# A change to a kernel

A Trainium2 kernel in raw Bass. Each change is traced through the code before it is run; then its result is given, and at the end why.

## The inputs

From the reference program:

~~~python
kernel_name = 'mk_vit_tower_d2_tok_img768_r4_accd10'
~~~

The reference program's inputs, by name, type and shape:

~~~text
x: float32 [4, 3, 224, 224]
L0_tok_conv_w: float32 [192, 3, 4, 4]
L0_tok_conv_b: float32 [192]
L0_tok_k_w: float32 [96, 192]
L0_tok_k_b: float32 [96]
L0_tok_v_w: float32 [96, 192]
L0_tok_v_b: float32 [96]
L0_tok_q_w: float32 [96, 192]
L0_tok_q_b: float32 [96]
L0_tok_proj_w: float32 [192, 96]
L0_tok_proj_b: float32 [192]
L0_attn_Wq: float32 [192, 64]
L0_attn_Wk: float32 [192, 64]
L0_attn_Wv: float32 [192, 192]
L0_attn_Wf: float32 [192, 64]
L0_attn_bf: float32 [64]
L0_attn_Wo: float32 [192, 192]
L0_attn_gamma: float32 [192]
L0_attn_beta: float32 [192]
L0_ffn_w1: float32 [192, 96]
L0_ffn_b1: float32 [96]
L0_ffn_w2: float32 [96, 8]
L0_ffn_b2: float32 [8]
L0_ffn_down_w: float32 [8, 192, 256]
L0_ffn_down_b: float32 [8, 256]
L0_ffn_up_w: float32 [8, 256, 192]
L0_ffn_gamma: float32 [192]
L0_ffn_beta: float32 [192]
L1_attn_w_qkv: float32 [576, 192]
L1_attn_w_proj: float32 [192, 192]
L1_attn_b_proj: float32 [192]
L1_ffn_w_in: float32 [1024, 192]
L1_ffn_g_in: float32 [192]
L1_ffn_w_out: float32 [192, 512]
L1_ffn_g_out: float32 [512]
~~~

## The kernel

This version passes the check below. Parts that the changes do not touch are left out, as marked.

~~~python
from contextlib import ExitStack
import concourse.bass as bass
from concourse import mybir
F32 = mybir.dt.float32
F32R = mybir.dt.float32r
BF16 = mybir.dt.bfloat16
U32 = mybir.dt.uint32
I32 = mybir.dt.int32
ACT = mybir.ActivationFunctionType
ALU = mybir.AluOpType
AX = mybir.AxisListType
B = 4
TOK = 3136
D = 192
KC = 96
T = 112
TPI = TOK // T
NT = B * TPI
CH = 448
TPC = CH // T
CPI = TOK // CH
NC = B * CPI
X1 = 49
LO = 64
XS = LO + X1
KT = 25
KEYS_A = 1600
KEYS_B = TOK - KEYS_A
HALF = 1664
BLOCKS = KEYS_B // 512
REST = KEYS_A - KEYS_B
UNITS = 2 * BLOCKS * TPC + 1
ZMIN = -13.815509557963773
SHIFT_SLOT = 11
PROJECT_SLOTS = (2, 4)
Y_SLOT = 7
REST_UNIT = 18
SLOTS = 13
E = 8
HID = 256
REGION = TOK * B + CH
NTILE = 2 * TOK * B // CH + E - 1
ROWS = E * REGION + (E - 1) * CH
def allocator(nc, ctx, held=None):
    def sb(name, shape, dt=F32):
        return ctx.enter_context(nc.sbuf_tensor(name, shape, dt))
    def ps(name, shape, dt=F32):
        return ctx.enter_context(nc.psum_tensor(name, shape, dt))
    def sem(name):
        s = ctx.enter_context(nc.semaphore(name))
        if held is not None:
            held.append(s)
        return s
    return sb, ps, sem
def mixer_phase(nc, ins, h, bns, eye, held):
    with ExitStack() as ctx:
        sb, ps, sem = allocator(nc, ctx, held)
        conv = sb("conv", [KC, 2, X1])
        wqkv = sb("wqkv", [KC, 3, 2, 96])
        bqkv = sb("bqkv", [1, 3, 96])
        projT = sb("projT", [96, D + 1])
        projb = sb("projb", [1, D + 1])
        e48 = sb("e48", [1, 128])
        wT = sb("wT", [96, 3, 128])
        A2 = sb("A2", [X1, XS])
        W2 = sb("W2", [128, D + 1])
        eyer = sb("eyer", [T, T], F32R)
        xq = sb("xq", [X1, TOK])
        x32 = sb("x32", [XS, HALF])
        xh = [sb(f"xh_{i}", [XS, HALF], F32R) for i in range(2)]
        xl = [sb(f"xl_{i}", [XS, HALF], F32R) for i in range(2)]
        xkey = [sb(f"xkey_{i}", [128, KT, LO]) for i in range(2)]
        ynext = sb("ynext", [XS, CH])
        y32 = sb("y32", [XS, CH])
        ysum = sb("ysum", [XS, CH])
        yh1 = sb("yh1", [XS, CH], F32R)
        yh = sb("yh", [XS, CH], F32R)
        yl = sb("yl", [XS, CH], F32R)
        pmax = sb("pmax", [T, TPC, 2 * BLOCKS + 1])
        negmax = sb("negmax", [T, TPC, XS], F32R)
        prob = [sb(f"prob{i}", [128, 2, CH]) for i in range(3)]
        oT = sb("oT", [128, CH])
        rden = sb("rden", [T, TPC, 1])
        pscore = [ps(f"pscore{i}", [128, 2, 512]) for i in range(2)]
        ppre = [ps(f"ppre{i}", [T, 512]) for i in range(2)]
        pout = ps("pout", [128, 512])
        pmisc = ps("pmisc", [128, 512])
        w_in = sem("w_in")
        x_in = sem("x_in")
        key_in = [sem(f"key_in{i}") for i in range(2)]
        xq_in = sem("xq_in")
        y_hi = sem("y_hi")
        y_kept = sem("y_kept")
        zeroed = sem("zeroed")
        x_split = sem("x_split")
        fold_mm = sem("fold_mm")
        folded = sem("folded")
        y_mm = sem("y_mm")
        y_out = sem("y_out")
        pre_mm = sem("pre_mm")
        pre_max = sem("pre_max")
        max_ready = sem("max_ready")
        shift_mm = sem("shift_mm")
        y_shifted = sem("y_shifted")
        scores = sem("scores")
        exped = sem("exped")
        pv = sem("pv")
        o_out = sem("o_out")
        proj_mm = sem("proj_mm")
        proj_out = sem("proj_out")
        dvec = sem("dvec")
        proj_rden = sem("proj_rden")
# ... lines 113 to 118 stand in the diff
            sp.dma_start(conv[:], ins["conv"]).then_inc(w_in, 16)
            sp.dma_start(wqkv[:], ins["wqkv"]).then_inc(w_in, 16)
            sp.dma_start(bqkv[:], ins["bqkv"]).then_inc(w_in, 16)
            sp.dma_start(projT[:], ins["projT"]).then_inc(w_in, 16)
# ... lines 123 to 128 stand in the diff
                else:
                    sp.wait_ge(x_split, 2 * b)
                sp.dma_start(x32[0:X1, 0:KEYS_A], ins["xT"][b][:, 0:KEYS_A]).then_inc(x_in, 16)
                sp.dma_start(x32[LO:XS, 0:KEYS_B], ins["xT"][b][:, KEYS_A:TOK]).then_inc(x_in, 16)
                if b >= 2:
                    sp.wait_ge(pv, SLOTS * CPI * (b - 1))
# ... lines 135 to 141 stand in the diff
            nc.gpsimd.memset(negmax[:].bitcast(F32), 0.0).then_inc(zeroed, 1)
            nc.gpsimd.memset(wT[:], 0.0).then_inc(zeroed, 1)
            pool.wait_ge(zeroed, 3)
            nc.gpsimd.memset(A2[:], 0.0).then_inc(zeroed, 1)
            pool.wait_ge(zeroed, 4)
            def split(b):
                pool.wait_ge(x_in, 32 * (b + 1))
                if b >= 2:
                    pool.wait_ge(pv, SLOTS * CPI * (b - 1))
                nc.gpsimd.tensor_copy(xh[b % 2][:], x32[:]).then_inc(x_split, 1)
                pool.wait_ge(x_split, 2 * b + 1)
                nc.gpsimd.tensor_tensor(xl[b % 2][:], x32[:], xh[b % 2][:].bitcast(F32),
                                        ALU.subtract).then_inc(x_split, 1)
            for g in range(NC):
                pool.wait_ge(y_out, g + 1)
                if g:
                    pool.wait_ge(pre_max, g * UNITS)
                nc.gpsimd.tensor_copy(yh1[:], ynext[:]).then_inc(y_hi, 1)
                if g:
                    pool.wait_ge(y_shifted, 2 * g)
                nc.gpsimd.tensor_copy(y32[:], ynext[:]).then_inc(y_kept, 1)
                if g % CPI == 3 and g // CPI + 1 < B:
                    split(g // CPI + 1)
        @block.scalar
        def _(act):
            def slots(g):
                for j in range(SLOTS):
                    act.wait_ge(scores, g * SLOTS + j + 1)
                    if j >= 3:
                        act.wait_ge(pv, g * SLOTS + j - 2)
                    elif j == 0 and not (isinstance(g, int) and g == 0):
                        act.wait_ge(pv, g * SLOTS)
                    if j < SLOTS - 1:
                        nc.scalar.activation(prob[j % 3][:, :, :], pscore[j % 2][:, :, 0:CH],
                                             ACT.Exp).then_inc(exped, 1)
                    else:
                        nc.scalar.activation(prob[j % 3][:, 0, :], pscore[j % 2][:, 0, 0:CH],
                                             ACT.Exp).then_inc(exped, 1)
                act.wait_ge(pv, (g + 1) * SLOTS)
                if not (isinstance(g, int) and g == 0):
                    act.wait_ge(proj_mm, 2 * g)
                nc.scalar.copy(oT[:], pout[:, 0:CH]).then_inc(o_out, 1)
            act.wait_ge(x_in, 32)
            nc.scalar.copy(xh[0][:], x32[:]).then_inc(x_split, 1)
            nc.scalar.preload_act_table(ACT.Exp)
            slots(0)
            with act.Fori(1, NC) as g:
                slots(g)
        @block.tensor
        def _(pe):
            pe.wait_ge(w_in, 16 * 7)
            for i in range(3):
                for c in range(2):
                    pe.matmul(pmisc[0:96, i * 64:i * 64 + X1], wqkv[:, i, c, :], conv[:, c, :],
                              start=(c == 0), stop=False)
                pe.matmul(pmisc[0:96, i * 64:i * 64 + X1], bqkv[:, i, :], e48[:, 0:X1],
                          start=False, stop=True).then_inc(fold_mm, 1)
            pe.wait_ge(folded, 5)
            pe.matmul(ppre[0][0:X1, 0:XS], wT[:, 0, 0:X1], wT[:, 1, 0:XS], start=True, stop=True).then_inc(fold_mm, 1)
            pe.matmul(pout[:, 0:D + 1], wT[:, 2, :], projT[:], start=True, stop=False)
            pe.matmul(pout[:, 0:D + 1], e48[:], projb[:], start=False, stop=True).then_inc(fold_mm, 1)
            pe.wait_ge(folded, 8)
# ... lines 204 to 221 stand in the diff
            def shift(g):
                pe.wait_ge(max_ready, g + 1)
                for q in range(TPC):
                    mm = pe.matmul(pmisc[0:XS, q * T:(q + 1) * T], negmax[:, q, :], eyer[:],
                                   start=True, stop=True)
                mm.then_inc(shift_mm, 1)
            def slot_scores(g, b, j, half, passes=(0, 0, 0), run=lambda half: half):
                if j >= 2:
                    pe.wait_ge(exped, g * SLOTS + j - 1)
                elif j == 0:
                    pe.wait_ge(exped, g * SLOTS)
                keys = slice(j * 128, (j + 1) * 128)
                for n, (x, y) in enumerate(((xh, yh), (xl, yh), (xh, yl))):
                    if n != 1 and passes[n // 2]:
                        half = run(half)
                    if j == 0 and n == 0:
                        pe.wait_ge(y_shifted, 2 * g + 1)
                    if j == 0 and n == 2:
                        pe.wait_ge(y_shifted, 2 * g + 2)
                    for i in (1 - half, half) if j < SLOTS - 1 else (0,):
                        rows = slice(i * LO, i * LO + X1)
                        mm = pe.matmul(pscore[j % 2][:, i, 0:CH], x[b % 2][rows, keys], y[rows], start=(n == 0),
                                       stop=(n == 2), tile_position=(i * LO, 0))
                mm.then_inc(scores, 1)
                if passes[2]:
                    half = run(half)
                return half
            def slot_pv(g, b, j):
                pe.wait_ge(exped, g * SLOTS + j + 1)
                if j == 0:
                    pe.wait_ge(o_out, g)
                if j < SLOTS - 1:
                    for i in range(2):
                        mm = pe.matmul(pout[i * LO:(i + 1) * LO, 0:CH], xkey[b % 2][:, 2 * j + i, :],
                                       prob[j % 3][:, i, :], start=(j == 0), stop=(i == 1 and j == SLOTS - 2),
                                       tile_position=(0, i * LO))
                else:
                    mm = pe.matmul(pout[0:LO, 0:CH], xkey[b % 2][:, 2 * j, :], prob[j % 3][:, 0, :],
                                   start=False, stop=True, tile_position=(0, 0))
                mm.then_inc(pv, 1)
            def project(g, r):
                for i in range(2):
                    q = 2 * r + i
                    mm = pe.matmul(pmisc[0:T, i * (D + 1):(i + 1) * (D + 1)], oT[:, q * T:(q + 1) * T], W2[:],
                                   start=True, stop=True, skip_group_check=True)
                mm.then_inc(proj_mm, 1)
            def chunk(g, b, nxt, after, first=False):
                todo = list(range(UNITS)) if nxt is not None else []
                def first_pass(half):
                    if not todo:
                        return half
                    u = todo.pop(0)
                    first_scores(g + 1, nxt[0], u)
                    return units[u][1]
                if nxt is not None:
                    pe.wait_ge(y_hi, g + 2)
                    if nxt[0] != b:
                        pe.wait_ge(x_split, 2 * (nxt[0] + 1))
                        pe.wait_ge(key_in[nxt[0] % 2], 16 * (nxt[0] // 2 + 1))
                half = slot_scores(g, b, 0, 1, (1, 1, 0), first_pass)
                for j in range(SLOTS):
                    if j < SLOTS - 1:
                        passes = (j < SHIFT_SLOT, j < SHIFT_SLOT, j == Y_SLOT)
                        half = slot_scores(g, b, j + 1, half, passes, first_pass)
                    if j in PROJECT_SLOTS and not first:
                        if j == PROJECT_SLOTS[0]:
                            pe.wait_ge(o_out, g)
                        else:
                            pe.wait_ge(proj_out, 4 * g - 2)
# ... lines 291 to 297 stand in the diff
                    if j == SHIFT_SLOT and nxt is not None:
                        if after is not None:
                            pe.wait_ge(y_out, g + 3)
                        elif not first:
# ... lines 302 to 316 stand in the diff
                chunk(b * CPI, b, (b, 1), (b, 2), first=(b == 0))
                with pe.Fori(1, CPI - 2) as c:
                    chunk(b * CPI + c, b, (b, c + 1), (b, c + 2))
                more = b + 1 < B
                chunk(b * CPI + CPI - 2, b, (b, CPI - 1), (b + 1, 0) if more else None)
                chunk(b * CPI + CPI - 1, b, (b + 1, 0) if more else None, (b + 1, 1) if more else None)
            pe.wait_ge(o_out, NC)
            pe.wait_ge(proj_out, 4 * NC - 4)
            project(NC - 1, 0)
            pe.wait_ge(proj_out, 4 * NC - 2)
            project(NC - 1, 1)
        @block.vector
        def _(dve):
            dve.wait_ge(w_in, 16 * 7)
            nc.vector.tensor_copy(eyer[:], eye[0:T, 0:T]).then_inc(folded, 1)
            dve.wait_ge(zeroed, 4)
            dve.wait_ge(fold_mm, 3)
            nc.vector.tensor_scalar(wT[:, 0, 0:X1], pmisc[0:96, 0:X1], 96 ** -0.5, None,
                                    ALU.mult).then_inc(folded, 1)
            nc.vector.tensor_copy(wT[:, 1:3, 0:X1],
                                  pmisc[0:96, 64:192].rearrange("p (i c) -> p i c", i=2)[:, :, 0:X1]).then_inc(folded, 1)
            nc.vector.tensor_copy(wT[:, 1, LO:XS], pmisc[0:96, 64:64 + X1]).then_inc(folded, 1)
            nc.vector.tensor_copy(wT[:, 2, LO:XS], pmisc[0:96, 128:128 + X1]).then_inc(folded, 1)
            dve.wait_ge(fold_mm, 5)
# ... lines 341 to 362 stand in the diff
                    nc.vector.tensor_reduce(negmax[:, :, X1 - 1:XS:LO],
                                            pmax[:].unsqueeze(2).broadcast_to([T, TPC, 2, 2 * BLOCKS + 1]),
                                            AX.X, ALU.max, negate=True).then_inc(max_ready, 1)
            def shift_y(g, first=False):
                dve.wait_ge(shift_mm, g + 1)
                dve.wait_ge(y_kept, g + 1)
                nc.vector.tensor_tensor(ysum[:], y32[:], pmisc[0:XS, 0:CH], ALU.add).then_inc(dvec, 1)
                dve.wait_ge(dvec, g + 1)
                if not first:
                    dve.wait_ge(scores, g * SLOTS)
                nc.vector.tensor_copy(yh[:], ysum[:]).then_inc(y_shifted, 1)
                dve.wait_ge(y_shifted, 2 * g + 1)
                nc.vector.tensor_tensor(yl[:], ysum[:], yh[:].bitcast(F32), ALU.subtract).then_inc(y_shifted, 1)
            def take_projected(g, r):
                dve.wait_ge(proj_mm, 2 * g + r + 1)
                two = pmisc[0:T, 0:2 * (D + 1)].rearrange("p (i c) -> p i c", i=2)
                nc.vector.reciprocal(rden[:, 2 * r:2 * r + 2, :], two[:, :, D:D + 1]).then_inc(proj_rden, 1)
                dve.wait_ge(proj_rden, 2 * g + r + 1)
                for i in range(2):
                    nc.vector.tensor_scalar(h[:, g * TPC + 2 * r + i, :], two[:, i, 0:D], rden[:, 2 * r + i, :], None,
                                            ALU.mult).then_inc(proj_out, 1)
            def take_stats(g):
                for q in range(TPC):
                    nc.vector.bn_stats(bns[:, g * TPC + q, :], h[:, g * TPC + q, :]).then_inc(stat_out, 1)
            def chunk(g, first=False, last=False, enter=True):
                if not last:
                    for u in range(UNITS):
                        if not first and u in (8, 12):
                            take_projected(g - 1, (8, 12).index(u))
                        if not first and u == 16:
                            dve.wait_ge(proj_out, 4 * g)
                        if enter and u == 19:
                            take_y(g + 2)
                        take_max(g + 1, u)
                        if not first and u == 16:
                            take_stats(g - 1)
                    shift_y(g + 1)
                else:
                    take_projected(g - 1, 0)
                    take_projected(g - 1, 1)
# ... lines 403 to 411 stand in the diff
                chunk(g)
            chunk(NC - 2, enter=False)
            chunk(NC - 1, last=True)
            take_projected(NC - 1, 0)
            take_projected(NC - 1, 1)
            dve.wait_ge(proj_out, 4 * NC)
            take_stats(NC - 1)
def inverse_root(nc, dve, link, out, var, root, t):
    link(nc.vector.reciprocal(root, root))
    link(nc.vector.tensor_tensor(t, root, root, ALU.mult))
    link(nc.vector.tensor_tensor(t, t, var, ALU.mult))
    link(nc.vector.tensor_scalar(t, t, -0.5, 1.5, ALU.mult, ALU.add))
    return nc.vector.tensor_tensor(out, root, t, ALU.mult)
def finish_stats(nc, name, bns, mean, rstd, vtok, eps, held=(), own=None):
    with ExitStack() as ctx:
        sb, ps, sem = allocator(nc, ctx, own)
        dif = sb(f"dif_{name}", [T, NT])
        var = sb(f"var_{name}", [T, NT])
        root = sb(f"root_{name}", [T, NT])
        done = sem(f"stats_{name}")
        ready = sem(f"var_{name}_ready")
        rooted = sem(f"root_{name}_ready")
        block = ctx.enter_context(nc.Block())
        if held:
            @block.sync
            def _(sp):
                for s in held:
                    sp.sem_clear(s)
        @block.scalar
        def _(act):
            nc.scalar.preload_act_table(ACT.Sqrt)
            act.wait_ge(ready, 1)
            nc.scalar.activation(root[:], var[:], ACT.Sqrt).then_inc(rooted, 1)
        @block.vector
        def _(dve):
            nc.vector.tensor_tensor(mean[:], bns[:, :, 1], bns[:, :, 4], ALU.add).then_inc(done, 1)
            nc.vector.tensor_tensor(dif[:], bns[:, :, 1], bns[:, :, 4], ALU.subtract).then_inc(done, 1)
            nc.vector.tensor_tensor(var[:], bns[:, :, 2], bns[:, :, 5], ALU.add).then_inc(done, 1)
            dve.wait_ge(done, 3)
            nc.vector.tensor_scalar(mean[:], mean[:], 0.5, None, ALU.mult).then_inc(done, 1)
            nc.vector.scalar_tensor_tensor(dif[:], dif[:], D / 4, dif[:], ALU.mult, ALU.mult).then_inc(done, 1)
            dve.wait_ge(done, 5)
            nc.vector.tensor_tensor(var[:], var[:], dif[:], ALU.add).then_inc(done, 1)
            dve.wait_ge(done, 6)
            nc.vector.tensor_scalar(vtok[:], var[:], 1.0 / D, None, ALU.mult).then_inc(done, 1)
            dve.wait_ge(done, 7)
            nc.vector.tensor_scalar(var[:], vtok[:], eps, None, ALU.add).then_inc(ready, 1)
            count = [7]
            def link(ins):
                count[0] = count[0] + 1
                ins.then_inc(done, 1)
                dve.wait_ge(done, count[0])
            dve.wait_ge(ready, 1)
            dve.wait_ge(rooted, 1)
            inverse_root(nc, dve, link, rstd[:], var[:], root[:], dif[:])
def retention_phase(nc, ins, h, bns, mean, rstd, eye, held):
    M = 64
    V1 = D + 1
    with ExitStack() as ctx:
        sb, ps, sem = allocator(nc, ctx, held)
        wqk = sb("wqk", [KC, 2, 128])
        wff = sb("wff", [KC, 2, 128])
        bff = sb("bff", [128, 1])
        wv = sb("wv", [KC, 2, D])
        wo = sb("wo", [KC, 2, D])
        betb = sb("betb", [KC, 2, T])
        brow = sb("brow2", [T, D])
        spare = sb("spare2", [T, 1])
        gam = sb("gam", [KC, 2])
        bet = sb("bet", [KC, 2])
        sgn = sb("sgn", [128, 1])
        mask = sb("mask", [T, T])
        ones = sb("ones_scan", [128, CH])
        eps5 = sb("eps5", [T, TPC])
        mhalf = sb("mhalf4", [T, TPC])
        xn = sb("xn2", [T, TPC, D])
        xT = sb("xT2", [KC, 2, CH])
        gate = sb("gate2", [128, CH])
        elu = sb("elu2", [128, CH])
        cum = sb("cum2", [128, CH])
# ... lines 492 to 517 left out
        block = ctx.enter_context(nc.Block())
# ... lines 519 to 525 left out
        def _(pool):
# ... lines 527 to 531 left out
            def chunk(g, first=False):
                if not first:
# ... lines 534 to 538 left out
            chunk(0, first=True)
# ... lines 540 to 542 left out
        def _(pe):
# ... lines 544 to 559 left out
            def project(g):
                pe.wait_ge(S["xT_out"], g + 1)
                for dst, w, done in ((pff, wff, "ff_mm"), (pqk, wqk, "qk_mm")):
                    for c in range(2):
                        mm = pe.matmul(dst[:, 0:CH], w[:, c, :], xT[:, c, :], start=(c == 0), stop=(c == 1))
                    mm.then_inc(S[done], 1)
            def values(g, first=False):
                if not first:
                    pe.wait_ge(S["hh_out"], g)
                for q in range(TPC):
                    for c in range(2):
                        mm = pe.matmul(pvo[:, q // 2, (q % 2) * V1:(q % 2) * V1 + D], xT[:, c, q * T:(q + 1) * T],
# ... lines 572 to 583 left out
            def attend(g, reset, first):
                if not first:
# ... lines 586 to 617 left out
            def chunk(g, reset=False, first=False, last=False):
# ... lines 619 to 621 left out
                attend(g, reset, first)
# ... lines 623 to 630 left out
            values(0, first=True)
            chunk(0, reset=True, first=True)
# ... lines 633 to 643 left out
        def _(act):
# ... lines 645 to 649 left out
            def gate_and_values(g, first=False):
# ... lines 651 to 656 left out
                if not first:
# ... lines 658 to 677 left out
            gate_and_values(0, first=True)
# ... lines 679 to 682 left out
        def _(dve):
# ... lines 684 to 698 left out
            def normalise(g):
                for q in range(TPC):
                    t = g * TPC + q
                    ts = nc.vector.tensor_scalar(xn[:, q, :], h[:, t, :], mean[:, bass.ds(t, 1)], rstd[:, bass.ds(t, 1)],
                                                 ALU.subtract, ALU.mult)
                ts.then_inc(S["xn_ready"], 1)
            def take_x(g):
                dve.wait_ge(S["xtr_mm"], g + 1)
                nc.vector.tensor_copy(xT[:, :, :], ptr[:, :, 0:CH]).then_inc(S["xT_out"], 1)
# ... lines 708 to 738 left out
            def scan(g, reset, sums=None):
                dve.wait_ge(S["gate_out"], 2 * g + 2)
                nc.vector.tensor_tensor_scan(cum[:], ones[:], gate[:], 0.0 if reset else tail[:],
                                             ALU.mult, ALU.subtract).then_inc(S["dvec"], 1)
# ... lines 743 to 771 left out
            def chunk(g, reset_next=False, first=False, last=False, enter=True):
                if not first:
# ... lines 774 to 779 left out
                if not first:
# ... lines 781 to 783 left out
                if not first:
# ... lines 785 to 805 left out
            chunk(0, first=True)
# ... lines 807 to 823 left out
        sb, ps, sem = allocator(nc, ctx)
# ... lines 825 to 841 left out
def route_phase(nc, ins, h, mean, rstd, eye, weights, gate, slot, shift, tile_e, tile_r, rows_in):
    down, uph, upl = weights
    G3 = 3
    with ExitStack() as ctx:
        sb, ps, sem = allocator(nc, ctx)
# ... lines 847 to 851 left out
        before = sb("before3", [T, T])
# ... lines 853 to 868 left out
        which = sb("which3", [T, TPC, E], U32)
# ... lines 870 to 877 left out
        more = sb("more3", [T, E, TOK * B // CH])
        need = sb("need3", [T, E])
        cumul = sb("cumul3", [T, E])
        bound = sb("bound3", [T, TOK * B // CH])
# ... lines 882 to 896 left out
        block = ctx.enter_context(nc.Block())
# ... lines 898 to 900 left out
        pieces += [(down[:, :, half, :], down[:, :, 2 + half, :],
                    stage[:, half, :].rearrange("p (e d) -> p e d", e=E)) for half in range(2)]
        pieces += [(uph[:, half * E:(half + 1) * E].rearrange("p e d -> p (e d)"),
                    upl[:, half * E:(half + 1) * E].rearrange("p e d -> p (e d)"),
                    stage[:, half, 0:UPH]) for half in range(2)]
        def chunks(eng, chunk):
            for g in range(3):
                chunk(g, g, 0, first=(g == 0))
# ... lines 909 to 914 left out
        def _(sp):
            for dst, name in ((w1s[:], "w1"), (b1[:], "b1"), (w2[:], "w2"), (before[:], "before"),
                              (number[:], "number"), (region[:], "region"), (steps[:], "steps")):
                sp.dma_start(dst, ins[name]).then_inc(S["w_in"], 16)
            for half in range(2):
                sp.dma_start(stage[:, half, :], ins["down"][:, half].rearrange("p e d -> p (e d)")).then_inc(
                    stage_in[half], 16)
# ... lines 922 to 926 left out
            for half in range(2):
                sp.wait_ge(S["split"], 2 + half)
                sp.dma_start(stage[:, half, 0:UPH],
                             ins["up"][:, half * E // 2:(half + 1) * E // 2].rearrange("p e m d -> p (e m d)")
                             ).then_inc(stage_in[half], 16)
# ... lines 932 to 938 left out
        def _(pool):
# ... lines 940 to 944 left out
            def chunk(g, i, n, first=False, last=False, enter=True):
                if not first:
# ... lines 947 to 958 left out
        def _(pe):
# ... lines 960 to 987 left out
            def rank(g):
                pe.wait_ge(S["sel_out"], g + 1)
                out = prk[:].rearrange("p (q e) -> p q e", e=E)
                pe.matmul(out[:, 0:1, :], before[:], sel[:, 0:1, :], start=True, stop=True, skip_group_check=True)
                pe.matmul(out[:, 1:TPC + 1, :], ones[:], sel[:, 0:1, :].broadcast_to([T, TPC, E]), start=True, stop=False,
                          skip_group_check=True)
                pe.matmul(out[:, 1:TPC, :], before[:], sel[:, 1:TPC, :], start=False, stop=False, skip_group_check=True)
# ... lines 995 to 999 left out
            def chunk(g, i, n, first=False, last=False, enter=True):
# ... lines 1001 to 1013 left out
        def _(act):
# ... lines 1015 to 1030 left out
            def chunk(g, i, n, first=False, last=False, enter=True):
# ... lines 1032 to 1035 left out
                if first:
# ... lines 1037 to 1048 left out
        def _(dve):
            LINKS = 9
            def normalise(g, i, n=0):
                if not isinstance(g, int) or g >= 3:
                    dve.wait_ge(scattered[i], 16 * 2 * TPC * n)
                for q in range(TPC):
                    t = g * TPC + q
                    ts = nc.vector.tensor_scalar(xn[i][:, q, 0:D], h[:, t, :], mean[:, bass.ds(t, 1)],
                                                 rstd[:, bass.ds(t, 1)], ALU.subtract, ALU.mult)
                for q in range(TPC):
                    t = g * TPC + q
                    ts = nc.vector.tensor_scalar(xn[i][:, q, D:256], h[:, t, 128:D], mean[:, bass.ds(t, 1)],
                                                 rstd[:, bass.ds(t, 1)], ALU.subtract, ALU.mult)
                ts.then_inc(S["xn_ready"], 1)
            def take_low(g):
                dve.wait_ge(S["xT_out"], g + 1)
                nc.vector.tensor_tensor(xtl[:], ptr[:, 0, 0:CH], xth[:, 0, :].bitcast(F32), ALU.subtract)
                nc.vector.tensor_tensor(xth[64:128, 1, :], ptr[64:128, 1, 0:CH], xth[64:128, 1, :].bitcast(F32),
                                        ALU.subtract).then_inc(S["xL_out"], 1)
            def softmax_head(g):
# ... lines 1069 to 1072 left out
                nc.vector.tensor_tensor(lg[:], logit, peak[:].broadcast_to([T, TPC, E]),
                                        ALU.subtract).then_inc(S["lg_out"], 1)
# ... lines 1075 to 1110 left out
            def split_low(n):
                hi, lo, src = pieces[n]
                dve.wait_ge(S["high"], n + 1)
                if n == 0:
                    nc.vector.tensor_tensor(lo[:, 0], src[:, 0], hi[:, 0].bitcast(F32), ALU.subtract)
                    nc.vector.tensor_tensor(lo[0:64, 1], src[0:64, 1], hi[0:64, 1].bitcast(F32),
                                            ALU.subtract).then_inc(S["split"], 1)
                else:
                    rows = slice(0, 64 if n == 2 else 128)
                    nc.vector.tensor_tensor(lo[rows], src[rows], hi[rows].bitcast(F32),
                                            ALU.subtract).then_inc(S["split"], 1)
            def chunk(g, i, n, first=False, last=False, enter=True):
# ... lines 1123 to 1132 left out
                if first:
                    split_low(1)
                    split_low(2)
            def map_tiles():
# ... lines 1137 to 1142 left out
                nc.vector.tensor_tensor(count[:], run[:], region[:], ALU.subtract)
                K = TOK * B // CH
# ... lines 1145 to 1155 left out
                link(nc.vector.tensor_tensor(gone_t[:], steps[0:1], gone_t[:], ALU.subtract))
# ... lines 1157 to 1159 left out
                nc.vector.tensor_scalar(shift[:, 1:E], need[:, 0:E - 1], float(CH), float(REGION), ALU.mult,
                                        ALU.subtract)
# ... lines 1162 to 1172 left out
def tile_phase(nc, ins, eye, weights, slot, place, shift, tile_e, tile_r, rows_in, rows_out):
    down, uph, upl = weights
    with ExitStack() as ctx:
        sb, ps, sem = allocator(nc, ctx)
# ... lines 1177 to 1189 left out
        py = [ps(f"py3_{i}", [T, 2, 512]) for i in range(2)]
        names = ("w_in", "xtr_mm", "xT_out", "xL_out", "down_mm", "z_out", "zl_out", "up_mm", "y_out", "dvec")
# ... lines 1192 to 1195 left out
        block = ctx.enter_context(nc.Block())
# ... lines 1197 to 1204 left out
        def after(t, n):
            return not isinstance(t, int) or t >= n
        @block.sync
        def _(sp):
            sp.dma_start(downb[:], ins["downb"]).then_inc(S["w_in"], 16)
            def rows(ap, t):
                r0 = sp.value_load(tile_r[0:1, bass.ds(t, 1)], min_val=0, max_val=ROWS - CH)
                return ap[bass.ds(r0, CH)].rearrange("(p q) d -> p (q d)", p=T)
            def load(t, i):
                src = rows(rows_in, t)
                if after(t, 2):
# ... lines 1216 to 1218 left out
            def load_down(t, i):
                e = sp.value_load(tile_e[0:1, bass.ds(t, 1)], min_val=0, max_val=E - 1)
                src = down[:].bitcast(F32)[:, bass.ds(e, 1)].rearrange("p e w d -> p (e w d)")
                if after(t, 2):
# ... lines 1223 to 1236 left out
        def _(pe):
# ... lines 1238 to 1259 left out
            def up(t, i):
                e = expert(t)
                pe.wait_ge(S["zl_out"], 2 * t + 2)
                if not isinstance(t, int) or t >= 2:
                    pe.wait_ge(S["y_out"], 2 * t - 2)
# ... lines 1265 to 1283 left out
        def _(act):
# ... lines 1285 to 1301 left out
            def store(t, i):
                act.wait_ge(S["w_in"], 16)
                act.wait_ge(S["y_out"], 2 * t + 2)
                act.dma_start(rows_out[bass.ds(t * CH, CH)].rearrange("(p q) d -> p (q d)", p=T),
                              yb[i][:].rearrange("p q d -> p (q d)")).then_inc(y_store[i], 16)
            def tile(t, i, n, last=False, enter=True):
                if not last:
                    take_x(t + 1, 1 - i)
                if after(t, 2):
# ... lines 1311 to 1317 left out
        def _(pool):
            def tile(t, i, n, last=False, enter=True):
                for m in range(2):
# ... lines 1321 to 1323 left out
                    nc.gpsimd.tensor_tensor(zl[i][m][:], z[m][:], zh[i][m][:].bitcast(F32),
                                            ALU.subtract).then_inc(S["zl_out"], 1)
            tiles(pool, tile)
        @block.vector
        def _(dve):
            def take_low(t, i):
                dve.wait_ge(S["xT_out"], t + 1)
                nc.vector.tensor_tensor(xtl[i][:], ptr[:, 0, 0:CH], xth[i][:, 0, :].bitcast(F32), ALU.subtract)
                nc.vector.tensor_tensor(xth[i][64:128, 1, :], ptr[64:128, 1, 0:CH], xth[i][64:128, 1, :].bitcast(F32),
                                        ALU.subtract).then_inc(S["xL_out"], 1)
            def take_y(t, i, n):
                if not isinstance(t, int) or t >= 2:
                    dve.wait_ge(y_store[i], 16 * n)
                for pair in range(2):
                    dve.wait_ge(S["up_mm"], 2 * t + pair + 1)
                    nc.vector.tensor_copy(yb[i][:, 2 * pair:2 * pair + 2, :].rearrange("p q d -> p (q d)"),
                                          py[i][:, pair, 0:2 * D]).then_inc(S["y_out"], 1)
# ... lines 1341 to 1364 left out
def linear_attention_phase(nc, ins, h, bns, mean, rstd, eye, gate, place, rows_out):
# ... lines 1366 to 1368 left out
    with ExitStack() as ctx:
        sb, ps, sem = allocator(nc, ctx)
# ... lines 1371 to 1395 left out
        xTA = sb("xTA4", [128, TOK])
        xTB = sb("xTB4", [RB + 1, TOK])
        xh = sb("xh4", [128, 2, CH], F32R)
        xl = sb("xl4", [128, CH], F32R)
# ... lines 1400 to 1421 left out
        block = ctx.enter_context(nc.Block())
# ... lines 1423 to 1473 left out
        def _(pe):
# ... lines 1475 to 1492 left out
            def q_and_k(g):
                for m in range(3):
# ... lines 1495 to 1498 left out
                    elif m == 1 and g:
                        pe.wait_ge(S["b_sum"], g)
                    elif m == 2:
                        pe.wait_ge(S["a_sum"], 2 * g + 1)
                    cols = slice(m * 128, (m + 1) * 128)
                    steps = ((wh[:, 0, cols], xh[:, 0, :]), (wh[:, 0, cols], xl[:]), (wl[:, 0, cols], xh[:, 0, :]),
                             (wh[:, 1, cols], xh[:, 1, :]), (wl[:, 1, cols], xh[:, 1, :]))
# ... lines 1506 to 1560 left out
        def _(act):
# ... lines 1562 to 1587 left out
            def high(g):
                act.wait_ge(S["xtr_mm"], g + 1)
                nc.scalar.copy(xh[:, :, :], ptr[:, :, 0:CH]).then_inc(S["xH_out"], 1)
# ... lines 1591 to 1622 left out
        def _(dve):
# ... lines 1624 to 1668 left out
            def low(g):
                dve.wait_ge(S["xH_out"], g + 1)
                nc.vector.tensor_tensor(xl[:], ptr[:, 0, 0:CH], xh[:, 0, :].bitcast(F32), ALU.subtract)
                nc.vector.tensor_tensor(xh[64:128, 1, :], ptr[64:128, 1, 0:CH], xh[64:128, 1, :].bitcast(F32),
                                        ALU.subtract).then_inc(S["xL_out"], 1)
# ... lines 1674 to 1722 left out
            def split_weights():
# ... lines 1724 to 1727 left out
                for dst, src in ((slice(0, D), slice(0, D)), (slice(D, 256), slice(D + 128, 2 * D)),
                                 (slice(256, 2 * D), slice(D, D + 128))):
                    nc.vector.tensor_tensor(wl[:, 0, dst], wT[:, 0, src], wh[:, 0, dst].bitcast(F32), ALU.subtract)
                    tt = nc.vector.tensor_tensor(wl[0:64, 1, dst], wT[0:64, 1, src], wh[0:64, 1, dst].bitcast(F32),
                                                 ALU.subtract)
# ... lines 1733 to 1764 left out
def bit_ffn_phase(nc, ins, h, bns, mean, rstd, var, eye, out):
    HID = 512
    MAGIC = 12582912.0
    with ExitStack() as ctx:
        sb, ps, sem = allocator(nc, ctx)
# ... lines 1770 to 1786 left out
        xq = sb("xq5", [T, TPC, D], BF16)
        xT = sb("xT5", [KC, 2, CH], BF16)
# ... lines 1789 to 1810 left out
        names = ("w_in", "w_ready", "wc", "wsum_mm", "xq_out", "xtr_mm", "xT_out", "in_mm", "sg_out", "y_out", "yg_out",
# ... lines 1812 to 1814 left out
        block = ctx.enter_context(nc.Block())
# ... lines 1816 to 1829 left out
        def _(pool):
# ... lines 1831 to 1835 left out
            def weigh(g, pair):
                for q in (2 * pair, 2 * pair + 1):
                    if g:
                        pool.wait_ge(S["yr_out"], g)
                    pool.wait_ge(S["y_out"], g * TPC + q + 1)
# ... lines 1841 to 1849 left out
        def _(pe):
# ... lines 1851 to 1856 left out
            def transpose_in(g):
# ... lines 1858 to 1860 left out
                for q in range(TPC):
                    for c in range(2):
                        mm = pe.transpose(pxt[:, c, q * T:(q + 1) * T], xq[:, q, c * KC:(c + 1) * KC], eyeb[0:T, 0:T])
                mm.then_inc(S["xtr_mm"], 1)
            def into(g, q):
                if g * TPC + q >= 2:
                    pe.wait_ge(S["y_out"], g * TPC + q - 1)
                for dst, o in ((pga, HID), (pup, 0)):
                    for c in range(2):
                        mm = pe.matmul(dst[q % 2][0:T], xT[:, c, q * T:(q + 1) * T], winq[:, c, o:o + HID],
                                       start=(c == 0), stop=(c == 1))
                mm.then_inc(S["in_mm"], 1)
            def transpose_y(g):
                pe.wait_ge(S["yq_out"], 2 * g + 2)
                for half in range(2):
                    for k in range(2):
                        for q in range(TPC):
                            mm = pe.transpose(pyt[:, half, k * CH + q * T:k * CH + (q + 1) * T],
                                              yq[:, q, (2 * half + k) * 128:(2 * half + k + 1) * 128], eyeb[0:T, 0:T])
# ... lines 1880 to 1912 left out
        def _(act):
# ... lines 1914 to 1917 left out
            def take_x(g):
                act.wait_ge(S["xtr_mm"], g + 1)
                nc.scalar.copy(xT[:, :, :], pxt[:, :, :]).then_inc(S["xT_out"], 1)
# ... lines 1921 to 1924 left out
            def squares(g, q):
# ... lines 1926 to 1929 left out
                act.wait_ge(S["y_out"], g * TPC + q + 1)
# ... lines 1931 to 1936 left out
            def take_y(g):
                for half in range(2):
                    act.wait_ge(S["ytr_mm"], 2 * g + half + 1)
                    nc.scalar.copy(yT[:, 2 * half:2 * half + 2, :],
                                   pyt[:, half, 0:2 * CH].rearrange("p (k c) -> p k c", k=2)).then_inc(S["yT_out"], 1)
# ... lines 1942 to 1963 left out
        def _(dve):
            def weigh_in(g):
                for q in range(TPC):
                    t = g * TPC + q
                    ins_ = nc.vector.scalar_tensor_tensor(xg[:, q, :], h[:, t, :], mean[:, t:t + 1], gin[:],
                                                          ALU.subtract, ALU.mult)
# ... lines 1970 to 1999 left out
            link(nc.vector.tensor_scalar(win[:], win[:], MAGIC, 1.0, ALU.subtract, ALU.min))
            nc.vector.tensor_scalar(winq[:], win[:], -1.0, None, ALU.max).then_inc(S["w_ready"], 1)
            link(nc.vector.tensor_scalar(wout[:], wout[:], wsc[:, 3:4], MAGIC, ALU.mult, ALU.add))
            link(nc.vector.tensor_scalar(wout[:], wout[:], MAGIC, 1.0, ALU.subtract, ALU.min))
# ... lines 2004 to 2010 left out
            def quant_in(g):
# ... lines 2012 to 2023 left out
                nc.vector.tensor_scalar(xq[:], xr[:], MAGIC, None, ALU.subtract).then_inc(S["xq_out"], 1)
            def gated(g, q):
# ... lines 2026 to 2029 left out
                nc.vector.scalar_tensor_tensor(y[:, q, :], pup[q % 2][0:T], dx[g % 2][:, q:q + 1], sg[q % 2][:],
                                               ALU.mult, ALU.mult).then_inc(S["y_out"], 1)
# ... lines 2032 to 2095 left out
        sb, ps, sem = allocator(nc, ctx)
# ... lines 2097 to 2110 left out
def kernel(**inputs):
# ... lines 2112 to 2116 left out
    x = f["x"].reshape(B, 3, 56, 4, 56, 4).transpose(0, 1, 3, 5, 2, 4).reshape(B, 48, TOK)
    x1 = np.ones((B, X1, TOK), np.float32)
    x1[:, 0:48] = x
    lay["xT"] = x1
# ... lines 2121 to 2123 left out
    keys[:, 0:TOK, 0:X1] = x1.transpose(0, 2, 1)[:, tok]
# ... lines 2125 to 2164 left out
    lay["before"] = np.triu(np.ones((T, T), np.float32), 1)
# ... lines 2166 to 2178 left out
    arrays, ins = {}, {}
# ... lines 2180 to 2182 left out
        ins[name] = nc.dram_tensor(f"in_{name}", a.shape, mybir.dt.from_np(a.dtype), kind="ExternalInput").ap()
    out = nc.dram_tensor("out_0", (B, TOK, D), F32, kind="ExternalOutput").ap()
# ... lines 2185 to 2187 left out
~~~

## The check

Each version is built for the chip and then run in the instruction-level simulator with its race detector on. The run must end, and the outputs must be finite and agree with the reference within bounds. A version can fail by a data race, a semaphore race, a deadlock, NaN or inf, wrong values, a read of memory that it has not written, or a refusal by the build. The simulator fills memory that was never written with NaN and refuses most reads of bytes that still belong to an earlier tile.

## Change 1, to the kernel above

~~~diff
--- before.py
+++ after.py
@@ -113,6 +113,10 @@
         stat_out = sem("stat_out")
         units = [(q, half, block) for q in range(TPC) for block in range(BLOCKS) for half in range(2)]
         units.insert(REST_UNIT, (0, 0, BLOCKS))
+        def bank(u, depth):
+            half = units[u][1]
+            n = sum(units[v][1] == half for v in range(u)) % depth
+            return ppre[half][:, :] if n == 0 else pscore[n - 1][0:T, half, :]
         block = ctx.enter_context(nc.Block())
         @block.sync
         def _(sp):
@@ -123,6 +127,7 @@
             sp.dma_start(projb[:], ins["projb"]).then_inc(w_in, 16)
             sp.dma_start(e48[:], ins["e48"]).then_inc(w_in, 16)
             sp.dma_start(eye[:], ins["eye"]).then_inc(w_in, 16)
+            sp.dma_start(xq[:, 0:CH], ins["xT"][0][:, 0:CH]).then_inc(xq_in, 16)
             for b in range(B):
                 if b == 0:
                     sp.wait_ge(zeroed, 1)
@@ -135,7 +140,8 @@
                 sp.dma_start(xkey[b % 2][:], ins["xkey"][b]).then_inc(key_in[b % 2], 16)
                 if b >= 1:
                     sp.wait_ge(y_mm, CPI * b)
-                sp.dma_start(xq[:], ins["xT"][b]).then_inc(xq_in, 16)
+                first = 0 if b else CH
+                sp.dma_start(xq[:, first:TOK], ins["xT"][b][:, first:TOK]).then_inc(xq_in, 16)
         @block.gpsimd
         def _(pool):
             nc.gpsimd.memset(x32[:], 0.0).then_inc(zeroed, 1)
@@ -204,18 +210,22 @@
             def make_y(g, b, c):
                 pe.matmul(pmisc[0:XS, 0:CH], A2[:], xq[:, bass.ds(c * CH, CH)],
                           start=True, stop=True).then_inc(y_mm, 1)
-            def first_scores(g, b, u):
+            def first_scores(g, b, u, depth=1):
                 q, half, block = units[u]
                 rows = slice(half * LO, half * LO + X1)
                 before = [v for v in range(u) if units[v][1] == half]
-                pe.wait_ge(pre_max, g * UNITS + (before[-1] + 1 if before else 0))
+                out = bank(u, depth)
+                if len(before) >= depth:
+                    pe.wait_ge(pre_max, g * UNITS + before[-depth] + 1)
+                elif depth == 1:
+                    pe.wait_ge(pre_max, g * UNITS)
                 if block < BLOCKS:
-                    pe.matmul(ppre[half][:, :], yh1[rows, q * T:(q + 1) * T],
+                    pe.matmul(out[:, :], yh1[rows, q * T:(q + 1) * T],
                               xh[b % 2][rows, block * 512:(block + 1) * 512], start=True, stop=True,
                               tile_position=(half * LO, 0)).then_inc(pre_mm, 1)
                     return
                 for q in range(TPC):
-                    mm = pe.matmul(ppre[half][:, q * REST:(q + 1) * REST], yh1[rows, q * T:(q + 1) * T],
+                    mm = pe.matmul(out[:, q * REST:(q + 1) * REST], yh1[rows, q * T:(q + 1) * T],
                                    xh[b % 2][rows, BLOCKS * 512:KEYS_A], start=True, stop=True,
                                    tile_position=(half * LO, 0), skip_group_check=True)
                 mm.then_inc(pre_mm, 1)
@@ -291,7 +301,7 @@
                         project(g - 1, PROJECT_SLOTS.index(j))
                     if j == Y_SLOT and after is not None:
                         if after[0] != b and nxt[0] == b:
-                            pe.wait_ge(xq_in, 16 * (after[0] + 1))
+                            pe.wait_ge(xq_in, 16 * (after[0] + 2))
                         if not first:
                             pe.wait_ge(proj_out, 4 * g)
                         make_y(g + 2, *after)
@@ -302,15 +312,16 @@
                             pe.wait_ge(proj_out, 4 * g)
                         shift(g + 1)
                     slot_pv(g, b, j)
+            pe.wait_ge(xq_in, 16)
+            make_y(0, 0, 0)
+            pe.wait_ge(y_hi, 1)
+            pe.wait_ge(x_split, 1)
+            for u in range(UNITS):
+                first_scores(0, 0, u, 3)
             pe.wait_ge(x_split, 2)
             pe.wait_ge(key_in[0], 16)
-            pe.wait_ge(xq_in, 16)
-            make_y(0, 0, 0)
-            pe.wait_ge(y_out, 1)
-            pe.wait_ge(y_hi, 1)
+            pe.wait_ge(xq_in, 32)
             make_y(1, 0, 1)
-            for u in range(UNITS):
-                first_scores(0, 0, u)
             pe.wait_ge(y_out, 2)
             shift(0)
             for b in range(B):
@@ -341,22 +352,20 @@
             nc.vector.tensor_copy(A2[0:X1, :], ppre[0][0:X1, 0:XS]).then_inc(folded, 1)
             nc.vector.tensor_copy(W2[:], pout[:, 0:D + 1]).then_inc(folded, 1)
             nc.vector.memset(pmax[:], 0.0).then_inc(folded, 1)
-            dve.wait_ge(x_split, 1)
-            nc.vector.tensor_tensor(xl[0][:], x32[:], xh[0][:].bitcast(F32), ALU.subtract).then_inc(x_split, 1)
             def take_y(g):
                 dve.wait_ge(y_mm, g + 1)
                 if not (isinstance(g, int) and g == 0):
                     dve.wait_ge(y_kept, g)
                 nc.vector.tensor_copy(ynext[:], pmisc[0:XS, 0:CH]).then_inc(y_out, 1)
-            def take_max(g, u):
+            def take_max(g, u, depth=1):
                 q, half, block = units[u]
                 dve.wait_ge(pre_mm, g * UNITS + u + 1)
                 if block < BLOCKS:
-                    nc.vector.reduce_max(pmax[:, q, 2 * block + half:2 * block + half + 1], ppre[half][:, :],
+                    nc.vector.reduce_max(pmax[:, q, 2 * block + half:2 * block + half + 1], bank(u, depth),
                                          AX.X).then_inc(pre_max, 1)
                 else:
                     nc.vector.reduce_max(pmax[:, :, 2 * BLOCKS],
-                                         ppre[half][:, 0:TPC * REST].rearrange("p (q k) -> p q k", q=TPC),
+                                         bank(u, depth)[:, 0:TPC * REST].rearrange("p (q k) -> p q k", q=TPC),
                                          AX.X).then_inc(pre_max, 1)
                 if u == UNITS - 1:
                     dve.wait_ge(pre_max, (g + 1) * UNITS)
@@ -403,9 +412,11 @@
                     dve.wait_ge(proj_out, 4 * g)
                     take_stats(g - 1)
             take_y(0)
+            dve.wait_ge(x_split, 1)
+            nc.vector.tensor_tensor(xl[0][:], x32[:], xh[0][:].bitcast(F32), ALU.subtract).then_inc(x_split, 1)
+            for u in range(UNITS):
+                take_max(0, u, 3)
             take_y(1)
-            for u in range(UNITS):
-                take_max(0, u)
             shift_y(0, first=True)
             chunk(0, first=True)
             with dve.Fori(1, NC - 2) as g:
~~~

### Trace

1. The hunks in diff order.
- `bank(u, depth)` is new: it picks `ppre[half]` or `pscore[n - 1][0:T, half, :]`.
- SP gains an early `xq[:, 0:CH]` DMA that increments `xq_in`.
- The per-batch `xq` DMA starts at column `first`, 448 for b = 0 and 0 otherwise.
- `first_scores` takes `depth`, changing its `pre_max` waits and its output bank.
- The batch-boundary wait on `xq_in` becomes `16 * (after[0] + 2)`.
- The PE prologue is reordered: y(0), 25 units at depth 3, then the waits for `x_split` 2, `key_in[0]` 16 and `xq_in` 32, then y(1).
- `xl[0]` moves on DVE from before `take_y(0)` to after it, and `take_max` takes `depth`.
- `take_max(0, u, 3)` now runs before `take_y(1)`.

2. Bank rotation. `UNITS` = 2·3·4 + 1 = 25. The units of half 0 are u = 0, 2, ..., 16, the rest unit 18, and then 19, 21, 23. Half 1 takes 1, 3, ..., 17, 20, 22, 24.
- u = 0, 2, 4 go to `ppre[0]`, `pscore[0][:,0]` and `pscore[1][:,0]`.
- u = 6 returns to `ppre[0]` with before = [0, 2, 4]. `before[-3]` is 0, so it waits for `pre_max` 1, which is the read of unit 0.
- u = 18 has nine predecessors, so n = 0 and `before[-3]` = 12: a wait for 13. Unit 12 is the sixth of its half (zero-based), n = 0, the same bank.
- u = 24 is the eleventh of half 1 (zero-based), n = 2. `before[-3]` = 17 is the eighth, n = 2, and the wait is for 18.
Each reuse waits for exactly the reader of that bank. DVE calls the same function with depth 3, so it reads the bank that was written.

3. Do the two row tiles ever meet in one bank? `pscore` is [128, 2, 512] fp32, 2 KiB per half per partition, so `half` selects a separate bank. The two `ppre` tensors are separate as well. The Trainium skill's PSUM page forbids two row tiles writing one bank at the same time; here half 0 and half 1 never share one.

4. Shapes and legality. `pscore[n - 1][0:T, half, :]` is [112, 512], as `ppre` is. Its start partition is 0 and matches `tile_position=(half * LO, 0)`. The rest unit uses 4·64 = 256 columns. DVE reads one PSUM input and writes `pmax` in SBUF, which is legal.

5. Can slot scores of chunk 0 overwrite a `pscore` bank that DVE still reads? `slot_scores(0, ...)` waits only for `exped` 0 at j = 0. However, `shift(0)` stands before it with `pe.wait_ge(max_ready, g + 1)`. `max_ready` follows `dve.wait_ge(pre_max, (g + 1) * UNITS)`, that is 25, so all the reads are over. This closes. `ppre[0]` still held by the fold is closed by `pe.wait_ge(folded, 8)`.

6. Removal of `pe.wait_ge(y_out, 1)`. `make_y(1, 0, 1)` rewrites `pmisc`, which `take_y(0)` reads. PE now waits for `y_hi` 1, which Pool posts only after `pool.wait_ge(y_out, g + 1)` with g = 0. The order carries over. `yh1` is read after the same `y_hi` wait.

7. Deadlock in the new order? DVE does `take_y(0)`, waits for `x_split` 1 from ACT, writes `xl[0]` (`x_split` 2), then takes 25 maxima. PE needs y(0), `y_hi` 1 and `x_split` 1, then emits the units against `pre_max`. DVE does not wait for `y_mm` 2 until after unit 24, and PE has no wait on `y_out` 2 before `make_y(1)`. `take_y(1)` needs `y_kept` 1; Pool at g = 0 gives it without a `pre_max` wait. Pool at g = 1 needs `y_out` 2 and `pre_max` 25, both reachable. No cycle appears.

8. `x_split` values. `xh[0]` is posted by ACT as 1. DVE posts the second only after waiting for 1, so `pe.wait_ge(x_split, 1)` can be met only by ACT. PE reads `xh` alone in the units, and `xl` comes after the wait for 2. This closes.

9. `xq` bytes and totals. The early DMA writes columns 0:448 and the later one 448:3136, disjoint. `make_y(0)` reads 0:448 and `make_y(1)` reads 448:896 after 32. Batch 1 brings the total to 48 = 16·(1+2), batch 2 to 64. SP's `sp.wait_ge(y_mm, CPI * b)` at b = 1 keeps the batch 1 write behind seven y matmuls. The totals fit.

10. Which increments can meet `pe.wait_ge(xq_in, 16)`? SP issues the early copy with `.then_inc(xq_in, 16)`. It then passes `sp.wait_ge(zeroed, 1)`, a Pool memset of `x32`. It issues two `x32` copies and the `xkey` copy, and then `sp.dma_start(xq[:, first:TOK], ...).then_inc(xq_in, 16)`. For b = 0 the `y_mm` wait is skipped by `if b >= 1`, and the `pv` wait by `if b >= 2`. Nothing on SP waits for the first `xq` copy, or for PE having passed its wait of 16.

11. Does the shared SP queue order them? The Trainium skill's DMA page says completion is not FIFO per issuing engine. It also says two DMAs in flight on one semaphore can satisfy a lower threshold before the earlier one has landed. By that page's engine rule, 49 partitions give k = 7 for each copy, provided the access patterns are carried as written. Then 9 of each 16 are posted at once: 9 + 9 = 18 reaches 16 with no data landed. In whole increments of 16, the second copy's 16 may also be the one that meets the wait.

12. Does some other wait force the order? PE's earlier `w_in` 112 covers the seven weight copies, not `xq`. `folded` 8 depends on weights, memsets and matmuls only. So the second increment is concurrent with the wait for 16, and `make_y(0)` may read `xq[:, 0:CH]` unlanded. Before the change only one `xq` increment existed until `y_mm` 7, so 16 had a single source. The wait for 32 is a full total and is sound; only the wait for 16 is exposed.

13. Weighing. The bank rotation, the `pscore` reuse and the reordered prologue all close. The fault is `xq_in`: two unordered increments of 16 and a wait for the first 16. A data race on `xq[:, 0:CH]` is the consequence of the same defect, but the ambiguous wait is met first. Under typical simulated timing the small copy would land long before, so values would be right; the detector's ordering rule decides. The forecast is a semaphore race on `xq_in`, with the remaining chance on the detector accepting same-queue DMA order.

Verdict before the run: it fails with a semaphore race (chance of passing: 22 in 100).

### Result

The version failed with a semaphore race.

~~~text
SemaphoreRace: PE (I-387) waits for semaphore $104 xq_in >= 16, which can be met by SP (I-59) (incremented it to 16) and also by SP (I-64) (incremented it to 32): on hardware the wait may pass after either.
~~~

## Trying a fix

Steps 10 to 12 found it: SP I-59 is the early `xq` copy reaching 16, SP I-64 the second reaching 32, and PE I-387 waits for 16. SP must see 16 before issuing I-64; one wait supplies that order and keeps every threshold.

~~~diff
--- before.py
+++ after.py
@@ -141,4 +141,6 @@
                 if b >= 1:
                     sp.wait_ge(y_mm, CPI * b)
+                else:
+                    sp.wait_ge(xq_in, 16)
                 first = 0 if b else CH
                 sp.dma_start(xq[:, first:TOK], ins["xT"][b][:, first:TOK]).then_inc(xq_in, 16)
~~~

The second copy's increment now comes after the increment that PE counted, so only the early copy can meet 16. SP has already issued `x32` and `xkey` copies, and the early copy waits for nothing, so no cycle arises. Totals stay 32, 48, 64 and 80, and later copies remain behind `y_mm`. The remaining risk is a fault in the reordered prologue or the `pscore` rotation; steps 2, 5, 6, 7 and 8 hold there, so a pass is likely. Chance of passing: 89 in 100.

The patched version passed the check.

The run confirms that one wait on SP orders the two copies and lets every threshold stand; it does not try each hunk alone, and the patched version was not run on a chip. The patch cures the fault and keeps the whole change. It gives up one overlap: the remainder of `xq` is issued only once the early copy has landed, an order that a separate semaphore would not need.

## Why change 1 failed

The rule is that a wait for at least a count is safe from an increment it did not count when that increment is ordered after the wait, or after the increments that the wait counted. The Trainium skill's DMA page explains why issue order on SP gives neither. Before the change, `if b >= 1` with `sp.wait_ge(y_mm, CPI * b)` kept the next `xq` increment behind PE's wait. In the failing version on a chip, `make_y(0, 0, 0)` could read `xq` columns before they land, by that page; not run.

The trace in hindsight. The forecast before the run was right, and steps 10 to 12 decided it. Recounted, 49 partitions give k = 7, so each copy posts 9 at once and 18 exceeds 16; that rests on the access patterns being carried as written, as step 11 says. The totals 48 and 64 for batches 1 and 2 hold in the failing version and in the patched version. Step 5 is false in one detail: `slot_scores(0, ...)` does not wait only for `exped` 0 at j = 0, since it also has `pe.wait_ge(y_shifted, 2 * g + 1)` before its own first matmul; its conclusion stands. Step 13's doubt, that the detector might accept same-queue order, is settled by the message. The bank rotation, the `pscore` reuse and the moved `xl[0]` stand unchanged in the patched version. Step 7 can be followed in full, since the kernel and the diff together print every line of the mixer phase.

To carry over. When one DMA is split into two on the same semaphore, check that every wait below the new total has only one set of increments that can meet it. Issue order on one queue does not supply that; a separate semaphore or a wait between the copies does.
